# Ordering of the GpSimd constant fills for the V staging buffer and the key operand in the set-up phase of a fused attention and FFN kernel

A Trainium2 kernel in raw Bass, reviewed for correctness before it was run.

## The reference

~~~python
import numpy as np
import jax
import jax.numpy as jnp
def _softmax(x, axis=-1):
    return jax.nn.softmax(x, axis=axis)
def _gelu(x):
    return jax.nn.gelu(x, approximate=True)
def _silu(x):
    return jax.nn.silu(x)
def _sigmoid(x):
    return jax.nn.sigmoid(x)
def _layernorm(x, axis=-1, eps=1e-05):
    m = jnp.mean(x, axis=axis, keepdims=True)
    v = jnp.var(x, axis=axis, keepdims=True)
    return (x - m) / jnp.sqrt(v + eps)
def _scatter_add(tgt, idx, src, axis=0):
    return tgt.at[idx].add(src)
def _segment_sum(src, seg, n):
    return jax.ops.segment_sum(src, seg, n)
kernel_name = 'mk_sandwich_d1_jaxref_r8_39612c'
def setup_inputs(seed: int=0):
    np.random.seed(seed)
    _w = jnp.asarray
    def _L0_attn_setup():
        import jax, jax.numpy as jnp
        import numpy as np
        from math import sqrt
        EMBED = 128
        HEADS = 16
        key = jax.random.key(seed)
        k1, k2, k3, k4, k5 = jax.random.split(key, 5)
        x = jax.random.normal(k1, (2, 256, EMBED), dtype=jnp.float32)
        s = 1.0 / sqrt(EMBED)
        W_qkv = jax.random.normal(k2, (EMBED, 3 * EMBED), dtype=jnp.float32) * s
        b_qkv = jax.random.normal(k3, (3 * EMBED,), dtype=jnp.float32) * 0.01
        W_out = jax.random.normal(k4, (EMBED, EMBED), dtype=jnp.float32) * s
        b_out = jax.random.normal(k5, (EMBED,), dtype=jnp.float32) * 0.01
        return {'x': x, 'W_qkv': W_qkv, 'b_qkv': b_qkv, 'W_out': W_out, 'b_out': b_out}
    _L0_attn_in = _L0_attn_setup()
    def _L0_ffn_setup():
        import jax, jax.numpy as jnp
        import numpy as np
        D_MODEL = 128
        EXPANSION = 4
        D_HIDDEN = D_MODEL * EXPANSION
        NUM_STAGES = int(np.log2(D_HIDDEN))
        def butterfly(y, weights, dim):
            lead = y.shape[:-1]
            for stage in range(weights.shape[0]):
                s = 2 ** stage
                nb = dim // (2 * s)
                yr = y.reshape(*lead, nb, 2, s)
                a = yr[..., 0, :]
                b = yr[..., 1, :]
                w = weights[stage].reshape(nb, s, 2, 2)
                na = w[..., 0, 0] * a + w[..., 0, 1] * b
                nb2 = w[..., 1, 0] * a + w[..., 1, 1] * b
                y = jnp.stack([na, nb2], axis=-2).reshape(*lead, dim)
            return y
        key = jax.random.key(seed)
        ks = jax.random.split(key, 6)
        B, S = (4, 256)
        x = jax.random.normal(ks[0], (B, S, D_MODEL), jnp.float32)
        W_exp = jax.random.normal(ks[1], (D_MODEL, D_HIDDEN), jnp.float32) * 0.02
        b_exp = jnp.zeros((D_HIDDEN,), jnp.float32)
        up_weights = jax.random.normal(ks[2], (NUM_STAGES, D_HIDDEN // 2, 2, 2), jnp.float32) * 0.02
        up_bias = jnp.zeros((D_HIDDEN,), jnp.float32)
        down_weights = jax.random.normal(ks[3], (NUM_STAGES, D_HIDDEN // 2, 2, 2), jnp.float32) * 0.02
        W_con = jax.random.normal(ks[4], (D_HIDDEN, D_MODEL), jnp.float32) * 0.02
        b_con = jnp.zeros((D_MODEL,), jnp.float32)
        down_bias = jnp.zeros((D_MODEL,), jnp.float32)
        return dict(x=x, W_exp=W_exp, b_exp=b_exp, up_weights=up_weights, up_bias=up_bias, down_weights=down_weights, W_con=W_con, b_con=b_con, down_bias=down_bias)
    _L0_ffn_in = _L0_ffn_setup()
    _d = {'L0_attn_x': _L0_attn_in['x'], 'L0_attn_W_qkv': _L0_attn_in['W_qkv'], 'L0_attn_b_qkv': _L0_attn_in['b_qkv'], 'L0_attn_W_out': _L0_attn_in['W_out'], 'L0_attn_b_out': _L0_attn_in['b_out'], 'L0_ffn_W_exp': _L0_ffn_in['W_exp'], 'L0_ffn_b_exp': _L0_ffn_in['b_exp'], 'L0_ffn_up_weights': _L0_ffn_in['up_weights'], 'L0_ffn_up_bias': _L0_ffn_in['up_bias'], 'L0_ffn_down_weights': _L0_ffn_in['down_weights'], 'L0_ffn_W_con': _L0_ffn_in['W_con'], 'L0_ffn_b_con': _L0_ffn_in['b_con'], 'L0_ffn_down_bias': _L0_ffn_in['down_bias']}
    _x0 = _d['L0_attn_x']
    _d['L0_attn_x'] = jax.random.normal(jax.random.fold_in(jax.random.key(seed), 1), (4, 1024, 128), dtype=_x0.dtype)
    del _x0
    return _d
def reference(L0_attn_x, L0_attn_W_qkv, L0_attn_b_qkv, L0_attn_W_out, L0_attn_b_out, L0_ffn_W_exp, L0_ffn_b_exp, L0_ffn_up_weights, L0_ffn_up_bias, L0_ffn_down_weights, L0_ffn_W_con, L0_ffn_b_con, L0_ffn_down_bias):
    def _L0_attn_ref(x, W_qkv, b_qkv, W_out, b_out):
        import jax, jax.numpy as jnp
        import numpy as np
        from math import sqrt
        EMBED = 128
        HEADS = 16
        B, N, E = x.shape
        H = HEADS
        d = E // H
        qkv = x @ W_qkv + b_qkv
        q, k, v = jnp.split(qkv, 3, axis=2)
        q = q.reshape(B, N, H, d)
        k = k.reshape(B, N, H, d)
        v = v.reshape(B, N, H, d)
        energy = jnp.einsum('bqhe,bkhe->bqhk', q, k)
        attn = jax.nn.softmax(energy, axis=-1) / sqrt(E)
        out = jnp.einsum('bihv,bvhd->bihd', attn, v)
        out = out.reshape(B, N, E)
        return out @ W_out + b_out
    def _L0_ffn_ref(x, W_exp, b_exp, up_weights, up_bias, down_weights, W_con, b_con, down_bias):
        import jax, jax.numpy as jnp
        import numpy as np
        D_MODEL = 128
        EXPANSION = 4
        D_HIDDEN = D_MODEL * EXPANSION
        NUM_STAGES = int(np.log2(D_HIDDEN))
        def butterfly(y, weights, dim):
            lead = y.shape[:-1]
            for stage in range(weights.shape[0]):
                s = 2 ** stage
                nb = dim // (2 * s)
                yr = y.reshape(*lead, nb, 2, s)
                a = yr[..., 0, :]
                b = yr[..., 1, :]
                w = weights[stage].reshape(nb, s, 2, 2)
                na = w[..., 0, 0] * a + w[..., 0, 1] * b
                nb2 = w[..., 1, 0] * a + w[..., 1, 1] * b
                y = jnp.stack([na, nb2], axis=-2).reshape(*lead, dim)
            return y
        h = jnp.einsum('bsd,dh->bsh', x, W_exp) + b_exp
        h = butterfly(h, up_weights, D_HIDDEN)
        h = jax.nn.gelu(h + up_bias, approximate=False)
        h = butterfly(h, down_weights, D_HIDDEN)
        y = jnp.einsum('bsh,hd->bsd', h, W_con) + b_con
        return y + down_bias
    x = L0_attn_x
    x = x + _layernorm(_L0_attn_ref(_layernorm(x, axis=-1), L0_attn_W_qkv, L0_attn_b_qkv, L0_attn_W_out, L0_attn_b_out), axis=-1)
    x = x + _layernorm(_L0_ffn_ref(_layernorm(x, axis=-1), L0_ffn_W_exp, L0_ffn_b_exp, L0_ffn_up_weights, L0_ffn_up_bias, L0_ffn_down_weights, L0_ffn_W_con, L0_ffn_b_con, L0_ffn_down_bias), axis=-1)
    return x
_drawn_inputs = setup_inputs
def setup_inputs(seed=0):
    import zlib
    import numpy as np
    out = dict(_drawn_inputs(seed))
    spreads = {'L0_ffn_b_exp': (0.0, 0.1),
     'L0_ffn_up_bias': (0.0, 0.1),
     'L0_ffn_b_con': (0.0, 0.1),
     'L0_ffn_down_bias': (0.0, 0.1)}
    factors = {'L0_attn_b_qkv': 2.925}
    for name, (base, spread) in spreads.items():
        noise = np.random.default_rng([zlib.crc32(name.encode()), seed]).standard_normal(out[name].shape)
        drawn = base * np.exp(spread * noise) if base else spread * noise
        out[name] = jnp.asarray(drawn.astype(out[name].dtype))
    for name, factor in factors.items():
        out[name] = (out[name] * factor).astype(out[name].dtype)
    return out
~~~

## The kernel before

This version failed with a data race:

~~~text
RaceCondition: Serialization hazard (Pool instruction with Q7 core 4 writing SBUF partitions 64-79 then Pool instruction with Q7 core 0 writing SBUF partitions 64-79): the earlier instruction is Pool instruction #14 and engine Pool is only synchronized with Pool instructions through #10 when the current instruction issues; two Q7 cores both reading, or both writing, the same 16 SBUF partitions at the same time can corrupt data and hang the Pool engine (seen on trn2 hardware). Make the Pool engine wait for the earlier instruction's completion before it issues the current one.
Earlier instruction:
I-500 :  PL Memset out=[dt.float32@vst_set:[[2304, 128], [1, 2304]]] mode=Const constant=1093993715  update:S[vones_ready]++1
Current instruction:
I-501 :  PL Memset out=[dt.bfloat16@kx_set+524288:[[8192, 32], [1, 8192]]] mode=Const constant=16256  update:S[ones_cleared]++1
~~~

~~~python
import math
from contextlib import ExitStack
import numpy as np
import concourse.bass as bass
from concourse import mybir
FP32 = mybir.dt.float32
BF16 = mybir.dt.bfloat16
ALU = mybir.AluOpType
ACT = mybir.ActivationFunctionType
AX = mybir.AxisListType
P = 128
B, N, E = 4, 1024, 128
H = 16
D = E // H
HG = 4
NG = H // HG
GROUPS = B * NG
KT = N // P
TILES = B * KT
QH = N // 2
QT = QH // P
UNITS = GROUPS * 2
PARTS = 3
PROD = PARTS * PARTS * D
ROWS = PROD + PARTS
VW = D + 1
HID = 512
HC = HID // P
STAGES = int(math.log2(HID))
EPS = 1e-5
MW = 96
LEAD = 12
STEPS = KT
TB = 512
BT = TB // P
BLOCKS = B * N // TB
def attention_ffn_kernel(nc, x, w_qkv, b_qkv, w_out, b_out, w_exp, b_exp, up_w, up_b, down_w,
                         w_con, b_con, down_b, out):
    q_dram = nc.dram_tensor("q_parts", (GROUPS, PARTS, D * HG, N), BF16, kind="Internal").ap()
    k_dram = nc.dram_tensor("k_parts", (GROUPS, PARTS, D * HG, N), BF16, kind="Internal").ap()
    v_dram = nc.dram_tensor("v_ones", (GROUPS, P, KT * HG * VW), FP32, kind="Internal").ap()
    o_dram = nc.dram_tensor("o_sums", (GROUPS, 2, HG * VW, QH), FP32, kind="Internal").ap()
    ctx = ExitStack()
    with ctx:
        def sb(name, shape, dt=FP32):
            return ctx.enter_context(nc.sbuf_tensor(name, shape, dt))
        def sem(name):
            return ctx.enter_context(nc.semaphore(name))
        wqkv = sb("wqkv", [P, 3 * E])
        wqk = sb("wqk", [P, 2, E])
        brow = sb("brow", [1, 3 * E])
        brow_qk = sb("brow_qk", [1, 2, E])
        bqk = sb("bqk", [P, 2])
        bv = sb("bv", [P, E])
        wout = sb("wout", [P, E])
        bout = sb("bout", [P, E])
        wexp = sb("wexp", [P, HID])
        wcon = sb("wcon", [P, HC, E])
        bexp = sb("bexp", [1, HID])
        upb = sb("upb", [1, HID])
        bcon = sb("bcon", [P, E])
        bdown = sb("bdown", [P, E])
        bffn = sb("bffn", [P, E])
        ident = sb("ident", [P, P])
        ident_bf = sb("ident_bf", [P, P], BF16)
        one = sb("one", [1, 1])
        neghalf = sb("neghalf", [P, KT])
        eps_c = sb("eps_c", [P, KT])
        carrier = sb("carrier", [P, 1])
        wst = sb("wst", [P, 2, 4 * HID // 2])
        up_y = sb("up_y", [P, 2, HID])
        dn_y = sb("dn_y", [P, 2, HID])
        row_y = sb("row_y", [1, 2, HID])
        bf_t = sb("bf_t", [P, 2, HID])
        wdn = sb("wdn", [P, HC, E])
        bup = sb("bup", [P, HC])
        x_all = sb("x_all", [P, TILES, E])
        stats = sb("stats", [P, KT, 6])
        mv = sb("mv", [P, KT, 2])
        veps = sb("veps", [P, KT])
        rstd = sb("rstd", [P, KT])
        qx = sb("qx", [P, 2, 2, HG, QH], BF16)
        kx = sb("kx", [P, 2, HG, N], BF16)
        vg = sb("vg", [P, 2, KT, HG, VW])
        pr = sb("pr", [P, 4, 2, QH])
        mx = sb("mx", [P, HG * QT, 2])
        negm = sb("negm", [P, HG * QT])
        mres = sb("mres", [P, HG * QT])
        mparts = sb("mparts", [P, MW], BF16)
        mrow = sb("mrow", [PARTS * HG * QT, P], BF16)
        osb = sb("osb", [P, 2, QH])
        xn = sb("xn", [P, KT, E])
        xt = sb("xt", [P, N])
        qkf = sb("qkf", [P, 2, N])
        qkr = sb("qkr", [P, 2, N])
        qkp = sb("qkp", [P, 2, PARTS, 2, N], BF16)
        vst = sb("vst", [P, 2, NG, KT, HG, VW])
        o_in = sb("o_in", [2 * HG * VW, 2, 2, TB])
        rec = sb("rec", [P, BT * H])
        att = sb("att", [P, BT, E])
        att_t = sb("att_t", [P, TB])
        yb = sb("yb", [P, BT, E])
        st3 = sb("st3", [P, BT, 6])
        mv3 = sb("mv3", [P, BT, 2])
        ve3 = sb("ve3", [P, BT])
        rs3 = sb("rs3", [P, BT])
        x1 = sb("x1", [P, 2, BT, E])
        x1n = sb("x1n", [P, BT, E])
        x1t = sb("x1t", [P, 2, TB])
        gt = qkf[:, :, :].rearrange("p w (c t) -> p (w c) t", t=TB)
        y2 = sb("y2", [P, BT, E])
        res = sb("res", [P, 2, BT, E])
        ps = ctx.enter_context(nc.psum_tensor("ps", [P, 8, 512], FP32))
        ps_bf = ps[:, 7, :].bitcast(BF16)
        w_attn_loaded = sem("w_attn_loaded")
        w_ffn_loaded = sem("w_ffn_loaded")
        x_loaded = [sem(f"x_loaded{s}") for s in range(2)]
        consts_ready = sem("consts_ready")
        ones_cleared = sem("ones_cleared")
        perm_ready = sem("perm_ready")
        setup_mm = sem("setup_mm")
        setup_copied = sem("setup_copied")
        stats_ready = sem("stats_ready")
        mv_ready = sem("mv_ready")
        veps_ready = sem("veps_ready")
        rstd_ready = sem("rstd_ready")
        xn_ready = sem("xn_ready")
        xt_mm = sem("xt_mm")
        xt_ready = sem("xt_ready")
        qkv_mm = sem("qkv_mm")
        qkf_ready = sem("qkf_ready")
        v_copied = sem("v_copied")
        part1_ready = sem("part1_ready")
        res1_ready = sem("res1_ready")
        part2_ready = sem("part2_ready")
        part3_ready = sem("part3_ready")
        parts_stored = [sem(f"parts_stored{s}") for s in range(2)]
        kq_loaded = [sem(f"kq_loaded{s}") for s in range(2)]
        v_loaded = [sem(f"v_loaded{s}") for s in range(2)]
        max_scores = sem("max_scores")
        max_read = sem("max_read")
        mchain = sem("mchain")
        m_transposed = sem("m_transposed")
        m_copied = sem("m_copied")
        m_rows_loaded = sem("m_rows_loaded")
        exp_scores = sem("exp_scores")
        exp_done = sem("exp_done")
        pv_done = sem("pv_done")
        o_cleared = sem("o_cleared")
        o_copied = sem("o_copied")
        o_stored = [sem(f"o_stored{s}") for s in range(2)]
        bf_loaded = [sem(f"bf_loaded{s}") for s in range(2)]
        bf_step = sem("bf_step")
        ffn_mm = sem("ffn_mm")
        ffn_w_ready = sem("ffn_w_ready")
        o_in_loaded = [sem(f"o_in_loaded{s}") for s in range(2)]
        o_tr = sem("o_tr")
        rec_ready = sem("rec_ready")
        att_ready = sem("att_ready")
        att_tr = sem("att_tr")
        att_t_ready = sem("att_t_ready")
        y_mm = sem("y_mm")
        dch = sem("dch")
        ln_mv = sem("ln_mv")
        ln_veps = sem("ln_veps")
        ln_rstd = sem("ln_rstd")
        x1n_ready = sem("x1n_ready")
        x1_tr = sem("x1_tr")
        x1t_ready = sem("x1t_ready")
        h_mm = sem("h_mm")
        gelu_done = sem("gelu_done")
        y2_mm = sem("y2_mm")
        y2_read = sem("y2_read")
        res_ready = sem("res_ready")
        vones_ready = sem("vones_ready")
        res_stored = [sem(f"res_stored{s}") for s in range(2)]
        block = ctx.enter_context(nc.Block())
        N_ATTN_W, N_FFN_W = 5, 6
        STORES = 2 * PARTS + 1
        KQ = 16 * (2 * PARTS + PARTS * PARTS)
        MROW = 16 * PARTS
        OST = 16 * HG
        CH = 5
        STEP_IT = 4 * STEPS
        TURNS = UNITS * STEPS // STEP_IT
        BF_STEPS = 3 * 3 * STAGES + 2
        @block.sync
        def _(sp):
            for b in range(2):
                sp.dma_start(x_all[:, b * KT:(b + 1) * KT, :],
                             x[b].rearrange("(t p) e -> p t e", p=P)).then_inc(x_loaded[b], 16)
            sp.dma_start(wqkv[:, :], w_qkv).then_inc(w_attn_loaded, 16)
            sp.dma_start(brow[:, :], b_qkv.rearrange("(o n) -> o n", o=1)).then_inc(w_attn_loaded, 16)
            sp.dma_start(bv[:, :], b_qkv[2 * E:].partition_broadcast(P)).then_inc(w_attn_loaded, 16)
            sp.dma_start(wout[:, :], w_out).then_inc(w_attn_loaded, 16)
            sp.dma_start(bout[:, :], b_out.partition_broadcast(P)).then_inc(w_attn_loaded, 16)
            for b in range(2):
                sp.wait_ge(x_loaded[b], 16)
                sp.dma_start(x_all[:, (b + 2) * KT:(b + 3) * KT, :],
                             x[b + 2].rearrange("(t p) e -> p t e", p=P)).then_inc(x_loaded[b], 16)
            with sp.Fori(0, B // 2) as it:
                for s in range(2):
                    bt = it * 2 + s
                    sp.wait_ge(part1_ready, bt + 1)
                    sp.wait_ge(part2_ready, bt + 1)
                    sp.wait_ge(part3_ready, bt + 1)
                    for w, dst in ((0, q_dram), (1, k_dram)):
                        for i in range(PARTS):
                            sp.dma_start(dst[bass.ds(bt * NG, NG), i, :, :],
                                         qkp[:, s, i, w, :]).then_inc(parts_stored[s], 16)
                    sp.wait_ge(v_copied, bt + 1)
                    sp.dma_start(v_dram[bass.ds(bt * NG, NG), :, :].rearrange("g p f -> p g f"),
                                 vst[:, s].rearrange("p g t h c -> p g (t h c)")).then_inc(parts_stored[s], 16)
            for s in range(2):
                sp.wait_ge(parts_stored[s], 16 * STORES * (B // 2))
            sp.wait_ge(ones_cleared, 1)
            def load_group(slot, group):
                for j in range(PARTS):
                    r = j * PARTS * D
                    for half in range(2):
                        sp.dma_start(qx[r:r + PARTS * D, slot, half, :, :],
                                     q_dram[bass.ds(group, 1), :, :, half * QH:(half + 1) * QH]
                                     .rearrange("o i (e h) t -> (o i e) h t", h=HG)).then_inc(kq_loaded[slot], 16)
                    for i in range(PARTS):
                        sp.dma_start(kx[r + i * D:r + (i + 1) * D, slot].rearrange("r h t -> r (h t)"),
                                     k_dram[bass.ds(group, 1), j].rearrange("o (e h) t -> (o e) (h t)", h=HG)
                                     ).then_inc(kq_loaded[slot], 16)
            def load_v(slot, group):
                sp.dma_start(vg[:, slot].rearrange("p t h c -> p (t h c)"),
                             v_dram[bass.ds(group, 1)].rearrange("o p f -> (o p) f")).then_inc(v_loaded[slot], 16)
            def load_m_rows(turn, du):
                sp.wait_ge(m_copied, turn * 4 + du + 1)
                slot, half = (du // 2) % 2, du % 2
                for i in range(PARTS):
                    sp.dma_start(qx[PROD + i:PROD + i + 1, slot, half, :, :].rearrange("o h t -> o (h t)"),
                                 mrow[i * HG * QT:(i + 1) * HG * QT, :]).then_inc(m_rows_loaded, 16)
            def store_o(turn, du):
                half = du % 2
                sp.wait_ge(o_copied, turn * 4 + du + 1)
                for h in range(HG):
                    sp.dma_start(o_dram[bass.ds(turn * 2 + du // 2, 1), half, h * VW:(h + 1) * VW, :]
                                 .rearrange("o c t -> (o c) t"),
                                 osb[32 * h:32 * h + VW, half, :]).then_inc(o_stored[half], 16)
            def turn_dmas(turn, last):
                load_m_rows(turn, 1)
                store_o(turn, 0)
                load_m_rows(turn, 2)
                if not last:
                    sp.wait_ge(exp_scores, turn * 2 * STEP_IT + STEP_IT)
                    load_group(0, turn * 2 + 2)
                store_o(turn, 1)
                if not last:
                    sp.wait_ge(pv_done, turn * STEP_IT + STEP_IT // 2)
                    load_v(0, turn * 2 + 2)
                load_m_rows(turn, 3)
                store_o(turn, 2)
                if not last:
                    load_m_rows(turn, 4)
                    sp.wait_ge(exp_scores, turn * 2 * STEP_IT + 2 * STEP_IT)
                    load_group(1, turn * 2 + 3)
                store_o(turn, 3)
                if not last:
                    sp.wait_ge(pv_done, turn * STEP_IT + STEP_IT)
                    load_v(1, turn * 2 + 3)
            load_group(0, 0)
            load_group(1, 1)
            load_v(0, 0)
            load_v(1, 1)
            load_m_rows(0, 0)
            with sp.Fori(0, TURNS - 1) as turn:
                turn_dmas(turn, False)
            turn_dmas(TURNS - 1, True)
            def load_o(bt, half):
                for j in range(2):
                    sp.dma_start(o_in[:, half, j, :],
                                 o_dram[bass.ds(bt * NG + 2 * j, 2), half, :, :]).then_inc(o_in_loaded[half], 16)
            def store_res(bt, half):
                sp.wait_ge(res_ready, bt * 2 + half + 1)
                sp.dma_start(out[bass.ds(bt, 1), half * TB:(half + 1) * TB, :]
                             .rearrange("o (t p) e -> p (o t) e", p=P), res[:, half, :, :]
                             ).then_inc(res_stored[half], 16)
            for half in range(2):
                sp.wait_ge(o_stored[half], OST * GROUPS)
            for half in range(2):
                load_o(0, half)
            with sp.Fori(0, B - 1) as bt:
                for half in range(2):
                    sp.wait_ge(o_tr, bt * 2 + half + 1)
                    load_o(bt + 1, half)
                    store_res(bt, half)
            for half in range(2):
                store_res(B - 1, half)
            for half in range(2):
                sp.wait_ge(res_stored[half], 16 * B)
        @block.gpsimd
        def _(pool):
            nc.gpsimd.memset(ident[:, :], 0.0).then_inc(consts_ready, 1)
            nc.gpsimd.memset(ident_bf[:, :], 0.0).then_inc(consts_ready, 1)
            nc.gpsimd.memset(one[:, :], 1.0).then_inc(consts_ready, 1)
            nc.gpsimd.memset(neghalf[:, :], -0.5).then_inc(consts_ready, 1)
            nc.gpsimd.memset(eps_c[:, :], EPS).then_inc(consts_ready, 1)
            nc.gpsimd.memset(mparts[:, PARTS * HG * QT:], 0.0).then_inc(consts_ready, 1)
            pool.wait_ge(consts_ready, 6)
            for m in (ident, ident_bf):
                nc.gpsimd.affine_select(out=m[:, :], in_=m[:, :], compare_op=ALU.not_equal, fill=1.0,
                                        base=0, pattern=[[-1, P]], channel_multiplier=1).then_inc(consts_ready, 1)
            nc.gpsimd.memset(vst[:, :, :, :, :, :].rearrange("p s g t h c -> p (s g t h c)"),
                             math.sqrt(E)).then_inc(vones_ready, 1)
            nc.gpsimd.memset(kx[64:96, :, :, :].rearrange("p s h t -> p (s h t)"), 1.0).then_inc(ones_cleared, 1)
            with pool.Fori(0, B) as bt:
                pool.wait_ge(mv_ready, bt + 1)
                nc.gpsimd.tensor_tensor(veps[:, :], mv[:, :, 1], eps_c[:, :], ALU.add).then_inc(veps_ready, 1)
                pool.wait_ge(veps_ready, bt + 1)
                nc.gpsimd.tensor_tensor(rstd[:, :], veps[:, :], neghalf[:, :], ALU.pow).then_inc(rstd_ready, 1)
            steps = [0]
            def then(ins):
                ins.then_inc(bf_step, 1)
                steps[0] += 1
                pool.wait_ge(bf_step, steps[0])
            def butterfly(y_in, y_out, w, stride, rows, transposed):
                nb = HID // (2 * stride)
                y = y_in.rearrange("p (n r j) -> p n r j", r=2, j=stride)
                wv = w.rearrange("p (n j c) -> p n c j", j=stride, c=4)
                shape = [rows, nb, 2, stride]
                for r in range(2):
                    c = slice(2 * r, 2 * r + 2) if transposed else slice(r, r + 3, 2)
                    then(nc.gpsimd.tensor_tensor(
                        bf_t[0:rows, r, :].rearrange("p (n o j) -> p n o j", o=2, j=stride),
                        y[:, :, r:r + 1, :].to_broadcast(shape), wv[:, :, c, :], ALU.mult))
                then(nc.gpsimd.tensor_tensor(y_out, bf_t[0:rows, 0, :], bf_t[0:rows, 1, :], ALU.add))
            def load_stage(n):
                w, stage = (up_w, n) if n < STAGES else (down_w, 2 * STAGES - 1 - n)
                pool.dma_start(wst[:, n % 2, :],
                               w[stage].rearrange("k o i -> (k o i)").partition_broadcast(P)
                               ).then_inc(bf_loaded[n % 2], 16)
            load_stage(0)
            load_stage(1)
            pool.wait_ge(w_ffn_loaded, 16 * N_FFN_W)
            pool.wait_ge(setup_copied, 2)
            for n in range(2 * STAGES):
                pool.wait_ge(bf_loaded[n % 2], 16 * (n // 2 + 1))
                w = wst[:, n % 2, :]
                k = n % STAGES
                if n < STAGES:
                    butterfly(wexp[:, :] if k == 0 else up_y[:, (k + 1) % 2, :], up_y[:, k % 2, :], w,
                              2 ** k, P, False)
                    butterfly(bexp[:, :] if k == 0 else row_y[:, (k + 1) % 2, :], row_y[:, k % 2, :], w[0:1, :],
                              2 ** k, 1, False)
                else:
                    butterfly(dn_y[:, (k + 1) % 2, :], dn_y[:, k % 2, :], w, 2 ** (STAGES - 1 - k), P, True)
                if n + 2 < 2 * STAGES:
                    load_stage(n + 2)
            then(nc.gpsimd.tensor_tensor(row_y[:, 1, :], row_y[:, 0, :], upb[:, :], ALU.add))
            then(nc.gpsimd.tensor_tensor(bffn[:, :], bcon[:, :], bdown[:, :], ALU.add))
            assert steps[0] == BF_STEPS
            with pool.Fori(0, 3 * BLOCKS) as n:
                pool.wait_ge(ln_mv, n + 1)
                nc.gpsimd.tensor_tensor(ve3[:, :], mv3[:, :, 1], eps_c[:, 0:BT], ALU.add).then_inc(ln_veps, 1)
                pool.wait_ge(ln_veps, n + 1)
                nc.gpsimd.tensor_tensor(rs3[:, :], ve3[:, :], neghalf[:, 0:BT], ALU.pow).then_inc(ln_rstd, 1)
        @block.scalar
        def _(act):
            act.dma_start(wexp[:, :], w_exp).then_inc(w_ffn_loaded, 16)
            act.dma_start(wcon[:, :, :], w_con.rearrange("(c p) e -> p c e", p=P)).then_inc(w_ffn_loaded, 16)
            act.dma_start(bexp[:, :], b_exp.rearrange("(o n) -> o n", o=1)).then_inc(w_ffn_loaded, 16)
            act.dma_start(upb[:, :], up_b.rearrange("(o n) -> o n", o=1)).then_inc(w_ffn_loaded, 16)
            act.dma_start(bcon[:, :], b_con.partition_broadcast(P)).then_inc(w_ffn_loaded, 16)
            act.dma_start(bdown[:, :], down_b.partition_broadcast(P)).then_inc(w_ffn_loaded, 16)
            act.wait_ge(setup_mm, 2)
            nc.scalar.copy(dn_y[:, 1, :], ps[:, 1, :]).then_inc(setup_copied, 1)
            with act.Fori(0, B // 2) as it:
                for s in range(2):
                    bt = it * 2 + s
                    for b in range(2):
                        act.wait_ge(xt_mm, bt * 2 + b + 1)
                        nc.scalar.copy(xt[:, b * 512:(b + 1) * 512], ps[:, b, :]).then_inc(xt_ready, 1)
                    act.wait_ge(qkf_ready, bt + 1)
                    act.wait_ge(parts_stored[s], it * (16 * STORES))
                    nc.scalar.copy(qkp[:, s, 0, :, :], qkf[:, :, :]).then_inc(part1_ready, 1)
                    act.wait_ge(res1_ready, bt + 1)
                    nc.scalar.copy(qkp[:, s, 1, :, :], qkr[:, :, :]).then_inc(part2_ready, 1)
            def copy_o(turn, du):
                act.wait_ge(pv_done, turn * STEP_IT + STEPS * (du + 1))
                act.wait_ge(o_stored[du % 2], turn * (2 * OST) + (du // 2) * OST)
                nc.scalar.copy(osb[:, du % 2, :], ps[:, 6, :]).then_inc(o_copied, 1)
            def weights(turn):
                for s in range(STEP_IT):
                    if s % STEPS == 1 and s > 1:
                        copy_o(turn, s // STEPS - 1)
                    for j in range(2):
                        n = 2 * s + j
                        act.wait_ge(exp_scores, turn * 2 * STEP_IT + n + 1)
                        if j == 0:
                            act.wait_ge(pv_done, turn * STEP_IT + max(s - 1, 0))
                        nc.scalar.activation(pr[:, n % 4, :, :], ps[:, 2 + 2 * j:4 + 2 * j, :],
                                             ACT.Exp).then_inc(exp_done, 1)
                copy_o(turn, 3)
            act.wait_ge(o_cleared, 1)
            with act.Fori(0, TURNS - 1) as turn:
                weights(turn)
            weights(TURNS - 1)
            act.wait_ge(ffn_mm, 2)
            nc.scalar.copy(wdn[:, :, :], ps[:, 5, :]).then_inc(ffn_w_ready, 1)
            nc.scalar.copy(bup[:, :], ps[:, 6, 0:HC]).then_inc(ffn_w_ready, 1)
            act.wait_ge(ffn_w_ready, 2)
            def copy_att(t):
                act.wait_ge(att_tr, t + 1)
                nc.scalar.copy(att_t[:, :], ps[:, 2, :]).then_inc(att_t_ready, 1)
            def copy_x1(t, s):
                act.wait_ge(x1_tr, t + 1)
                nc.scalar.copy(x1t[:, s, :], ps[:, 4, :]).then_inc(x1t_ready, 1)
            def gelu(t, c):
                act.wait_ge(h_mm, t * HC + c + 1)
                nc.scalar.activation(gt[:, c, :], ps[:, 5 + c % 2, :], ACT.Gelu,
                                     bias=bup[:, c:c + 1]).then_inc(gelu_done, 1)
            def block_act(t, s, last):
                gelu(t, 0)
                gelu(t, 1)
                if not last:
                    copy_att(t + 1)
                gelu(t, 2)
                gelu(t, 3)
                if not last:
                    copy_x1(t + 1, 1 - s)
            copy_att(0)
            copy_x1(0, 0)
            with act.Fori(0, BLOCKS // 2 - 1) as i:
                for s in range(2):
                    block_act(i * 2 + s, s, False)
            block_act(BLOCKS - 2, 0, False)
            block_act(BLOCKS - 1, 1, True)
        @block.vector
        def _(dve):
            dve.wait_ge(w_attn_loaded, 16 * N_ATTN_W)
            for w in range(2):
                nc.vector.tensor_copy(wqk[:, w, :].rearrange("p (g e h) -> p g e h", e=D, h=HG),
                                      wqkv[:, w * E:(w + 1) * E].rearrange("p (g h e) -> p g e h", e=D, h=HG)
                                      ).then_inc(perm_ready, 1)
                nc.vector.tensor_copy(brow_qk[:, w, :].rearrange("p (g e h) -> p g e h", e=D, h=HG),
                                      brow[:, w * E:(w + 1) * E].rearrange("p (g h e) -> p g e h", e=D, h=HG)
                                      ).then_inc(perm_ready, 1)
            dve.wait_ge(setup_mm, 1)
            nc.vector.tensor_copy(bqk[:, :], ps[:, 0, 0:2]).then_inc(setup_copied, 1)
            dve.wait_ge(setup_copied, 2)
            dve.wait_ge(vones_ready, 1)
            with dve.Fori(0, B // 2) as it:
                for s in range(2):
                    bt = it * 2 + s
                    dve.wait_ge(x_loaded[s], (it + 1) * 16)
                    for t in range(KT):
                        last = nc.vector.bn_stats(stats[:, t, :],
                                                  x_all[:, bass.ds(bt * KT + t, 1), :].rearrange("p o e -> p (o e)"))
                    last.then_inc(stats_ready, 1)
                    dve.wait_ge(stats_ready, bt + 1)
                    nc.vector.tensor_copy(carrier[:, :], stats[:, 0, 0:1])
                    for t in range(KT):
                        last = nc.vector.bn_aggr(mv[:, t, :], stats[:, t, :])
                    last.then_inc(mv_ready, 1)
                    dve.wait_ge(rstd_ready, bt + 1)
                    dve.wait_ge(mv_ready, bt + 1)
                    for t in range(KT):
                        last = nc.vector.tensor_scalar(xn[:, t, :],
                                                       x_all[:, bass.ds(bt * KT + t, 1), :].rearrange("p o e -> p (o e)"),
                                                       mv[:, t, 0:1], rstd[:, t:t + 1], ALU.subtract, ALU.mult)
                    last.then_inc(xn_ready, 1)
                    dve.wait_ge(qkv_mm, bt * 2 + 1)
                    for w in range(2):
                        last = nc.vector.tensor_scalar_add(qkf[:, w, :].rearrange("p (b n) -> p b n", b=2),
                                                           ps[:, 2 + 2 * w:4 + 2 * w, :], bqk[:, w:w + 1])
                    last.then_inc(qkf_ready, 1)
                    dve.wait_ge(qkv_mm, bt * 2 + 2)
                    dve.wait_ge(parts_stored[s], it * (16 * STORES))
                    for t in range(KT):
                        last = nc.vector.tensor_tensor(
                            vst[:, s, :, t, :, 0:D],
                            ps[:, 6 + t // 4, (t % 4) * P:(t % 4 + 1) * P].rearrange("p (g h e) -> p g h e", h=HG, e=D),
                            bv[:, :].rearrange("p (g h e) -> p g h e", h=HG, e=D), ALU.add)
                    last.then_inc(v_copied, 1)
                    dve.wait_ge(part1_ready, bt + 1)
                    nc.vector.tensor_tensor(qkr[:, :, :], qkf[:, :, :], qkp[:, s, 0, :, :],
                                            ALU.subtract).then_inc(res1_ready, 1)
                    dve.wait_ge(part2_ready, bt + 1)
                    dve.wait_ge(res1_ready, bt + 1)
                    nc.vector.tensor_tensor(qkp[:, s, 2, :, :], qkr[:, :, :], qkp[:, s, 1, :, :],
                                            ALU.subtract).then_inc(part3_ready, 1)
            nc.vector.memset(ps[:, 6, :], 0.0).then_inc(o_cleared, 1)
            def split_maxima(turn, du):
                done = [turn * (4 * CH) + du * CH]
                def then(ins, wait=True):
                    ins.then_inc(mchain, 1)
                    done[0] = done[0] + 1
                    if wait:
                        dve.wait_ge(mchain, done[0])
                dve.wait_ge(max_read, (turn * 4 + du + 1) * (4 * STEPS))
                then(nc.vector.tensor_reduce(negm[:, :], mx[:, :, :], AX.X, ALU.max, negate=True))
                then(nc.vector.tensor_copy(mparts[:, 0 * HG * QT:1 * HG * QT], negm[:, :]))
                then(nc.vector.tensor_tensor(mres[:, :], negm[:, :], mparts[:, 0 * HG * QT:1 * HG * QT], ALU.subtract))
                then(nc.vector.tensor_copy(mparts[:, 1 * HG * QT:2 * HG * QT], mres[:, :]))
                then(nc.vector.tensor_tensor(mparts[:, 2 * HG * QT:3 * HG * QT], mres[:, :], mparts[:, 1 * HG * QT:2 * HG * QT], ALU.subtract), False)
            def copy_m(turn, du):
                dve.wait_ge(m_transposed, turn * 4 + du + 1)
                nc.vector.tensor_copy(mrow[:, :], ps_bf[0:PARTS * HG * QT, 0:P]).then_inc(m_copied, 1)
            def maxima(turn, c):
                r = c % STEPS
                for j in range(2):
                    for half in range(2):
                        dve.wait_ge(max_scores, turn * (4 * STEP_IT) + 4 * c + 2 * j + half + 1)
                        col = (r // 2) * QT + (r % 2) * 2 + j
                        nc.vector.tensor_reduce(mx[:, col, half:half + 1], ps[:, half, :], AX.X,
                                                ALU.max).then_inc(max_read, 1)
                if r == STEPS - 1:
                    split_maxima(turn, c // STEPS)
                if r == 0 and c > 0:
                    copy_m(turn, c // STEPS - 1)
            for c in range(LEAD):
                maxima(0, c)
            with dve.Fori(0, TURNS - 1) as turn:
                for s in range(STEP_IT):
                    maxima(turn, s + LEAD)
            for s in range(STEP_IT - LEAD):
                maxima(TURNS - 1, s + LEAD)
            copy_m(TURNS - 1, 3)
            def chain(base):
                done = [base]
                def then(ins):
                    ins.then_inc(dch, 1)
                    done[0] = done[0] + 1
                    dve.wait_ge(dch, done[0])
                return then
            def normalise(y, dst, then, n):
                for t in range(BT):
                    last = nc.vector.bn_stats(st3[:, t, :], y[:, t, :])
                then(last)
                nc.vector.tensor_copy(carrier[:, :], st3[:, 0, 0:1])
                for t in range(BT):
                    last = nc.vector.bn_aggr(mv3[:, t, :], st3[:, t, :])
                last.then_inc(ln_mv, 1)
                dve.wait_ge(ln_mv, n + 1)
                dve.wait_ge(ln_rstd, n + 1)
                for t in range(BT):
                    last = nc.vector.tensor_scalar(dst[:, t, :], y[:, t, :], mv3[:, t, 0:1], rs3[:, t:t + 1],
                                                   ALU.subtract, ALU.mult)
                return last
            def front(t, s, base, n):
                then = chain(base)
                dve.wait_ge(o_tr, t + 1)
                o = ps[:, 0:2, 0:2 * H * VW].rearrange("p k (t c) -> p k t c", c=VW)
                r = rec[:, :].rearrange("p (k t) -> p k t", k=2)
                then(nc.vector.reciprocal(r, o[:, :, :, D]))
                nc.vector.tensor_tensor(att[:, :, :].rearrange("p (k t) (h d) -> p k (t h) d", k=2, d=D),
                                        o[:, :, :, 0:D], r.unsqueeze(3).to_broadcast([P, 2, 2 * H, D]),
                                        ALU.mult).then_inc(att_ready, 1)
                dve.wait_ge(y_mm, t + 1)
                then(nc.vector.tensor_tensor(yb[:, :, :], ps[:, 3, :].rearrange("p (t e) -> p t e", e=E),
                                             bout[:, :].unsqueeze(1).to_broadcast([P, BT, E]), ALU.add))
                then(normalise(yb, yb, then, n))
                then(nc.vector.tensor_tensor(x1[:, s, :, :], yb[:, :, :], x_all[:, bass.ds(t * BT, BT), :],
                                             ALU.add))
                normalise(x1[:, s], x1n, then, n + 1).then_inc(x1n_ready, 1)
            def back(t, s, base, n, use):
                then = chain(base)
                dve.wait_ge(y2_mm, t + 1)
                ins = nc.vector.tensor_tensor(y2[:, :, :], ps[:, 7, :].rearrange("p (t e) -> p t e", e=E),
                                              bffn[:, :].unsqueeze(1).to_broadcast([P, BT, E]), ALU.add)
                ins.then_inc(y2_read, 1)
                dve.wait_ge(y2_read, t + 1)
                then(normalise(y2, y2, then, n))
                dve.wait_ge(res_stored[s], use * 16)
                nc.vector.tensor_tensor(res[:, s, :, :], y2[:, :, :], x1[:, s, :, :],
                                        ALU.add).then_inc(res_ready, 1)
            FRONT, BACK = 6, 2
            def block_dve(t, s, last, use):
                base = t * (FRONT + BACK) + FRONT
                if not last:
                    front(t + 1, 1 - s, base, t * 3 + 2)
                    back(t, s, base + FRONT, t * 3 + 4, use)
                else:
                    back(t, s, base, t * 3 + 2, use)
            front(0, 0, 0, 0)
            dve.wait_ge(bf_step, BF_STEPS)
            with dve.Fori(0, BLOCKS // 2 - 1) as i:
                for s in range(2):
                    block_dve(i * 2 + s, s, False, i)
            block_dve(BLOCKS - 2, 0, False, BLOCKS // 2 - 1)
            block_dve(BLOCKS - 1, 1, True, BLOCKS // 2 - 1)
        @block.tensor
        def _(pe):
            pe.wait_ge(perm_ready, 4)
            pe.wait_ge(consts_ready, 8)
            for w in range(2):
                last = nc.tensor.matmul(ps[:, 0, w:w + 1], brow_qk[0:1, w, :], one[:, :], start=True, stop=True)
            last.then_inc(setup_mm, 1)
            pe.wait_ge(w_ffn_loaded, 16 * N_FFN_W)
            for c in range(HC):
                last = nc.tensor.transpose(ps[:, 1, c * P:(c + 1) * P], wcon[:, c, :], ident[:, :])
            last.then_inc(setup_mm, 1)
            pe.wait_ge(setup_copied, 2)
            with pe.Fori(0, B) as bt:
                pe.wait_ge(xn_ready, bt + 1)
                for t in range(KT):
                    last = nc.tensor.transpose(ps[:, t // 4, (t % 4) * P:(t % 4 + 1) * P], xn[:, t, :], ident[:, :])
                    if t % 4 == 3:
                        last.then_inc(xt_mm, 1)
                pe.wait_ge(xt_ready, bt * 2 + 2)
                pe.wait_ge(qkf_ready, bt)
                for w in range(2):
                    for b in range(2):
                        last = nc.tensor.matmul(ps[:, 2 + 2 * w + b, :], wqk[:, w, :], xt[:, b * 512:(b + 1) * 512],
                                                start=True, stop=True)
                last.then_inc(qkv_mm, 1)
                pe.wait_ge(v_copied, bt)
                for t in range(KT):
                    last = nc.tensor.matmul(ps[:, 6 + t // 4, (t % 4) * P:(t % 4 + 1) * P],
                                            xt[:, t * P:(t + 1) * P], wqkv[:, 2 * E:3 * E], start=True, stop=True)
                last.then_inc(qkv_mm, 1)
            pe.wait_ge(qkf_ready, B)
            pe.wait_ge(v_copied, B)
            pe.wait_ge(o_cleared, 1)
            def transpose_m(turn, du):
                pe.wait_ge(mchain, turn * (4 * CH) + (du + 1) * CH)
                nc.tensor.transpose(ps_bf[0:MW, 0:P], mparts[:, :],
                                    ident_bf[:, :]).then_inc(m_transposed, 1)
            def max_tile(turn, c, j):
                r, slot = c % STEPS, (c // (2 * STEPS)) % 2
                if c % (2 * STEPS) == 0 and j == 0:
                    pe.wait_ge(kq_loaded[slot], (turn + c // STEP_IT + 1) * KQ)
                h, qt = r // 2, (r % 2) * 2 + j
                qhalf = (c // STEPS) % 2
                for half in range(2):
                    n = 4 * c + 2 * j + half
                    if n > 1:
                        pe.wait_ge(max_read, turn * (4 * STEP_IT) + n - 1)
                    nc.tensor.matmul(ps[:, half, :], qx[0:PROD, slot, qhalf, h, qt * P:(qt + 1) * P],
                                     kx[0:PROD, slot, h, half * 512:(half + 1) * 512],
                                     start=True, stop=True).then_inc(max_scores, 1)
                if r == 0 and j == 1 and c > 0:
                    transpose_m(turn, c // STEPS - 1)
            def score_pair(turn, s, j):
                slot, half, kt = s // (2 * STEPS), s // STEPS % 2, s % STEPS
                if kt == 0 and j == 0:
                    pe.wait_ge(m_rows_loaded, (turn * 4 + s // STEPS + 1) * MROW)
                pe.wait_ge(exp_done, turn * (2 * STEP_IT) + max(2 * s + j - 1, 0))
                for h in range(2):
                    last = nc.tensor.matmul(ps[:, 2 + 2 * j + h, :], kx[0:ROWS, slot, 2 * j + h, kt * P:(kt + 1) * P],
                                            qx[0:ROWS, slot, half, 2 * j + h, :],
                                            start=True, stop=True)
                last.then_inc(exp_scores, 1)
            def weigh_v(turn, s):
                slot, kt = s // (2 * STEPS), s % STEPS
                pe.wait_ge(exp_done, turn * (2 * STEP_IT) + 2 * s + 2)
                if s % (2 * STEPS) == 0:
                    pe.wait_ge(v_loaded[slot], (turn + 1) * 16)
                if kt == 0:
                    pe.wait_ge(o_copied, turn * 4 + s // STEPS)
                for h in range(HG):
                    last = nc.tensor.matmul(ps[32 * h:32 * h + VW, 6, :], vg[:, slot, kt, h, :],
                                            pr[:, 2 * (s % 2) + h // 2, h % 2, :],
                                            start=(kt == 0), stop=(kt == STEPS - 1))
                last.then_inc(pv_done, 1)
            def turn_pe(turn, last_turn):
                for s in range(STEP_IT):
                    ahead = not last_turn or s + LEAD < STEP_IT
                    end = s == STEP_IT - 1
                    score_pair(turn, s, 0)
                    if ahead and not end:
                        max_tile(turn, s + LEAD, 0)
                    score_pair(turn, s, 1)
                    if ahead and not end:
                        max_tile(turn, s + LEAD, 1)
                    if last_turn and s + LEAD == STEP_IT:
                        transpose_m(turn, 3)
                    if s > 0:
                        weigh_v(turn, s - 1)
                    if ahead and end:
                        max_tile(turn, s + LEAD, 0)
                        max_tile(turn, s + LEAD, 1)
                weigh_v(turn, STEP_IT - 1)
            for c in range(LEAD):
                max_tile(0, c, 0)
                max_tile(0, c, 1)
            with pe.Fori(0, TURNS - 1) as turn:
                turn_pe(turn, False)
            turn_pe(TURNS - 1, True)
            pe.wait_ge(bf_step, BF_STEPS)
            pe.wait_ge(exp_done, 2 * STEP_IT * TURNS)
            pe.wait_ge(o_copied, UNITS)
            pe.wait_ge(max_read, 4 * STEP_IT * TURNS)
            pe.wait_ge(m_copied, UNITS)
            for c in range(HC):
                last = nc.tensor.transpose(ps[:, 5, c * P:(c + 1) * P], dn_y[:, 0, c * P:(c + 1) * P], ident[:, :])
            last.then_inc(ffn_mm, 1)
            for c in range(HC):
                last = nc.tensor.matmul(ps[:, 6, c:c + 1], row_y[0:1, 1, c * P:(c + 1) * P], one[:, :],
                                        start=True, stop=True)
            last.then_inc(ffn_mm, 1)
            def untranspose(t, s, use):
                pe.wait_ge(o_in_loaded[s], (use + 1) * 32)
                rows = 2 * HG * VW
                for tt in range(BT):
                    for j in range(2):
                        c = (tt % 2) * 2 * rows + j * rows
                        last = nc.tensor.transpose(ps[:, tt // 2, c:c + rows], o_in[:, s, j, tt * P:(tt + 1) * P],
                                                   ident[0:rows, 0:rows])
                last.then_inc(o_tr, 1)
            def transpose_att(t):
                pe.wait_ge(att_ready, t + 1)
                for tt in range(BT):
                    last = nc.tensor.transpose(ps[:, 2, tt * P:(tt + 1) * P], att[:, tt, :], ident[:, :])
                last.then_inc(att_tr, 1)
            def project_out(t):
                pe.wait_ge(att_t_ready, t + 1)
                for tt in range(BT):
                    last = nc.tensor.matmul(ps[:, 3, tt * P:(tt + 1) * P], att_t[:, tt * P:(tt + 1) * P], wout[:, :],
                                            start=True, stop=True)
                last.then_inc(y_mm, 1)
            def transpose_x1(t):
                pe.wait_ge(x1n_ready, t + 1)
                for tt in range(BT):
                    last = nc.tensor.transpose(ps[:, 4, tt * P:(tt + 1) * P], x1n[:, tt, :], ident[:, :])
                last.then_inc(x1_tr, 1)
            def hidden(t, s, c):
                if c == 0:
                    pe.wait_ge(x1t_ready, t + 1)
                pe.wait_ge(gelu_done, t * HC + max(c - 1, 0))
                nc.tensor.matmul(ps[:, 5 + c % 2, :], up_y[:, 0, c * P:(c + 1) * P], x1t[:, s, :],
                                 start=True, stop=True).then_inc(h_mm, 1)
            def contract(t):
                pe.wait_ge(gelu_done, t * HC + HC)
                pe.wait_ge(y2_read, t)
                for tt in range(BT):
                    for c in range(HC):
                        last = nc.tensor.matmul(ps[:, 7, tt * P:(tt + 1) * P], gt[:, c, tt * P:(tt + 1) * P],
                                                wdn[:, c, :], start=(c == 0), stop=(c == HC - 1))
                last.then_inc(y2_mm, 1)
            def block_pe(t, s, last, use):
                if not last:
                    untranspose(t + 1, 1 - s, use)
                hidden(t, s, 0)
                hidden(t, s, 1)
                if not last:
                    transpose_att(t + 1)
                hidden(t, s, 2)
                hidden(t, s, 3)
                if not last:
                    project_out(t + 1)
                contract(t)
                if not last:
                    transpose_x1(t + 1)
            untranspose(0, 0, 0)
            transpose_att(0)
            project_out(0)
            transpose_x1(0)
            pe.wait_ge(ffn_w_ready, 2)
            with pe.Fori(0, BLOCKS // 2 - 1) as i:
                block_pe(i * 2, 0, False, i)
                block_pe(i * 2 + 1, 1, False, i + 1)
            block_pe(BLOCKS - 2, 0, False, BLOCKS // 2 - 1)
            block_pe(BLOCKS - 1, 1, True, 0)
    return nc
NAMES = ["L0_attn_x", "L0_attn_W_qkv", "L0_attn_b_qkv", "L0_attn_W_out", "L0_attn_b_out", "L0_ffn_W_exp",
         "L0_ffn_b_exp", "L0_ffn_up_weights", "L0_ffn_up_bias", "L0_ffn_down_weights", "L0_ffn_W_con",
         "L0_ffn_b_con", "L0_ffn_down_bias"]
def kernel(**inputs):
    import concourse.bacc as bacc
    from concourse.bass_utils import run_bass_kernel_spmd
    nc = bacc.Bacc("TRN2", target_bir_lowering=False, num_devices=1)
    arrays, args = {}, []
    for name in NAMES:
        a = np.ascontiguousarray(inputs[name])
        arrays[name] = a
        args.append(nc.dram_tensor(name, a.shape, mybir.dt.from_np(a.dtype), kind="ExternalInput").ap())
    out = nc.dram_tensor("out", (B, N, E), FP32, kind="ExternalOutput").ap()
    attention_ffn_kernel(nc, *args, out)
    got = run_bass_kernel_spmd(nc, [arrays], core_ids=[0])
    return got.results[0]["out"]
~~~

## The change

The set-up phase fills `vst` with sqrt(E), so that the ninth column of each head's V block yields the scaled softmax denominator. It also fills rows 64–95 of `kx` with 1.0, so that rows 72–74 add the negated maximum to the scores. The `kx` fill starts at partition 64, so different Q7 cores serve those partitions than in the full-height fills. The revision makes the Pool engine wait for each of the two fills to complete before it issues its next instruction.

~~~diff
--- before.py
+++ after.py
@@ -305,9 +305,11 @@
                 nc.gpsimd.affine_select(out=m[:, :], in_=m[:, :], compare_op=ALU.not_equal, fill=1.0,
                                         base=0, pattern=[[-1, P]], channel_multiplier=1).then_inc(consts_ready, 1)
             nc.gpsimd.memset(vst[:, :, :, :, :, :].rearrange("p s g t h c -> p (s g t h c)"),
                              math.sqrt(E)).then_inc(vones_ready, 1)
+            pool.wait_ge(vones_ready, 1)
             nc.gpsimd.memset(kx[64:96, :, :, :].rearrange("p s h t -> p (s h t)"), 1.0).then_inc(ones_cleared, 1)
+            pool.wait_ge(ones_cleared, 1)
             with pool.Fori(0, B) as bt:
                 pool.wait_ge(mv_ready, bt + 1)
                 nc.gpsimd.tensor_tensor(veps[:, :], mv[:, :, 1], eps_c[:, :], ALU.add).then_inc(veps_ready, 1)
                 pool.wait_ge(veps_ready, bt + 1)
~~~

## The check

The check is the build for the chip, then a run in the instruction-level simulator with its race detector on. The run must end, and the outputs must be finite and agree with the reference within bounds. The ways it can end:

A. it passes
B. a data race: two accesses to the same memory (SBUF, PSUM or DRAM) that nothing orders, a PSUM bank conflict among them
C. a semaphore race: a wait that different increments can meet, or an increment or clear that is not ordered with a wait and can change what the wait sees
D. deadlock or hang: instructions wait on each other for ever, whether the build finds the cycle, the simulator stops, or the run times out
E. NaN or inf turns up in an output or on the way
F. wrong values: finite, but they differ from the reference by more than the check allows
G. a read of memory that was never written or still holds another tile's data, or an access out of bounds
H. the build refuses the kernel: no space, an operand or instruction that the hardware rules do not allow, or a check of the builder such as low-precision accumulation
I. the chip stops the program with an error

## The review, before the run

**The reported hazard.** Core 4 writes partitions 64–79 in the `vst` fill, and core 0 writes them in the `kx` fill. `pool.wait_ge(vones_ready, 1)` now stands between the two, and the only increment is the `vst` fill's own. Each Q7 core takes its work in order, so completion on all eight cores also covers the two `affine_select` instructions before it. The Pool clock therefore moves past #14 before I-501 issues.

**The hazard after it.** The `kx` fill must not overlap a later full-height Pool instruction. `pool.wait_ge(ones_cleared, 1)` closes that. Every other Pool instruction starts at partition 0, either with 128 rows or with one row on core 0, so the core-to-partition map does not change again. The butterfly steps also wait on `bf_step` one at a time.

**New deadlock or semaphore race.** Both semaphores get exactly one increment, from instructions that depend on nothing later, and neither is cleared. DVE waits on `vones_ready` before it writes `vst`. SP waits on `ones_cleared` before it loads `kx` rows 64–71. PE inherits the ones rows through `kq_loaded`.

**Phase 1.** SP stores 7 transfers per slot and trip, and `parts_stored` waits are `it * 112`, then 224 at the end. No later transfer on that semaphore can be issued before the wait is met. `qkf`, `qkr`, `xt` and `xn` are each rewritten only after a wait that follows their last reader.

**Phase 2 counts.** TURNS is 8 and STEP_IT is 32.
- Max matmuls are 48 + 7·128 + 80 = 1024, which equals `4 * STEP_IT * TURNS`. DVE reads the same number.
- `m_rows_loaded` gets 48 per unit. The load for unit n+1 needs a transpose that PE issues four steps after its wait for unit n, so the two loads cannot fill each other's count.
- `kq_loaded` gets 240 per group, and the reload waits for all score pairs of that slot. By then the max tiles of that slot are also done.
- `pr` has four pair slots. Reuse is guarded by `pv_done` at `s - 1`.

**PSUM.** Banks 0–1 hold maxima, 2–5 scores, 6 the PV sums and 7 the transposed maxima. PE writes a bank again only after `max_read`, `exp_done`, `o_copied` or the DVE chain through `mchain`. The four PV groups share bank 6 but sit in different 32-partition quadrants. By the Trainium skill's "PSUM — Partial Sum Buffer" page, their starting matmuls therefore do not clear one another's bits. Bank 6 is zeroed first, so the full-height `copy_o` reads no unwritten data.

**Phase 3 counts.** Each front takes 6 `dch` steps and each back takes 2, and the last base is 7·8 + 6 = 62, as counted. Layer-norm indices run 0–23 against `3 * BLOCKS` = 24 Pool trips. `o_in_loaded` uses 32 per load, and `res_stored` ends at 64. SP issues `load_o(bt + 1, 0)` before it blocks on `store_res(bt, 0)`, so PE is not starved. `gt` aliases `qkf` only after all phase 1 readers are done.

**Layouts and values.** The product rows are 3·3·8 = 72, and rows 72–74 carry the three bf16 parts of the negated maximum. The `vst` constant sqrt(128) gives softmax/sqrt(E) after the reciprocal. The butterfly weight slices match `w[o, r]` going up and `w[r, o]` for the transposed down pass. `BF_STEPS` is 81 + 2 = 83. The folded FFN weights are tiny (roughly 1e-16) but well within fp32 range, and the FFN biases dominate that branch.

**Space.** The SBUF sum is about 201.5 KiB per partition, under the roughly 208 KiB usable. The earlier version already built with the same tensors.

**Least trusted place.** The earlier run stopped during set-up, so the three main phases get no support from that message. Among them, the interleaved SP transfers in `turn_dmas` deserve the least trust. Their order was walked at s = 4, 12, 15, 20, 28 and 31, and no cycle appeared.

Chances: A 87%, B 5%, C 2%, D 2%, E 0.5%, F 2%, G 0.5%, H 0.5%, I 0.5%.

Forecast: A

## The result

The version failed with a data race.

~~~text
RaceCondition: Single-core race (core 0)
WRITE(y2) without proper synchronization with prior op READ(y2) which is DVE instruction #1715, but this WRITE is only synchronized with DVE instructions through #1714.
Prior Instruction I-2937 : DVE TensorTensor wait:S[res_stored0]>=48 out=[dt.float32@res_set:[[1024, 128], [1, 512]]] in=[dt.float32@y2_set:[[512, 128], [1, 512]], dt.float32@x1_set:[[1024, 128], [1, 512]]] op=AluOpType.add  update:S[res_ready]++1
Current Instruction I-2939 : DVE TensorTensor wait:S[y2_mm]>=8 out=[dt.float32@y2_set:[[512, 128], [1, 512]]] in=[dt.float32@ps_set+3584:[[4096, 128], [1, 512]], dt.float32@bffn_set:[[128, 128], [0, 4], [1, 128]]] op=AluOpType.add  update:S[y2_read]++1
~~~

## The repair

A later version passed the same check. Against the failing version:

~~~diff
--- before.py
+++ after.py
@@ -561,6 +561,7 @@
                 normalise(x1[:, s], x1n, then, n + 1).then_inc(x1n_ready, 1)
             def back(t, s, base, n, use):
                 then = chain(base)
+                dve.wait_ge(res_ready, t)
                 dve.wait_ge(y2_mm, t + 1)
                 ins = nc.vector.tensor_tensor(y2[:, :, :], ps[:, 7, :].rearrange("p (t e) -> p t e", e=E),
                                               bffn[:, :].unsqueeze(1).to_broadcast([P, BT, E]), ALU.add)
~~~

## Why

**The lines.** `back` starts by overwriting `y2`: `ins = nc.vector.tensor_tensor(y2[:, :, :], ps[:, 7, :]...`. It ends by reading it: `nc.vector.tensor_tensor(res[:, s, :, :], y2[:, :, :], x1[:, s, :, :], ALU.add).then_inc(res_ready, 1)`. `y2` is a single buffer (`sb("y2", [P, BT, E])`), so each call of `back` overwrites what the previous call read last. The failing version has no DVE wait on `res_ready`. Only SP waits on it, in `store_res`.

**Why most trips are ordered.** `block_dve(t, ...)` runs `front(t + 1, ...)` and then `back(t, ...)` unless `last` is set. Between the closing add of `back(t - 1)` and the opening write of `back(t)` there is therefore a whole `front`. Its first `then(nc.vector.reciprocal(...))` makes DVE wait for a DVE instruction later than that add, and by then the add has finished. Nothing in `front` mentions `y2`. The protection is incidental.

**Where it is missing.** BLOCKS is 4·1024/512 = 8. The last two calls are `block_dve(BLOCKS - 2, 0, False, ...)`, which is `front(7)` then `back(6)`, and `block_dve(BLOCKS - 1, 1, True, ...)`, which is `back(7)` alone. No `front` separates `back(6)` from `back(7)`.

The message fits this pair exactly:
- The prior instruction waits for `res_stored0` >= 48. That is s = 0 with use = 3, so it is the closing add of `back(6)`, DVE instruction #1715.
- The current instruction waits for `y2_mm` >= 8, so it is the opening write of `back(7)`.
- DVE's last wait on its own work is the `then(normalise(y2, y2, then, n))` of `back(6)`, at `dch` 62. It covers the instruction just before the add, which fits "through #1714".

**Why `y2_mm` does not help.** `contract(7)` waits for `gelu_done` and for `y2_read` >= 7. That `y2_read` increment comes from the opening write of `back(6)`, before the add. The GELU chain leads back through `x1t_ready` to `x1n_ready` in `front(7)`, which comes earlier still. `y2_mm` can therefore reach 8 with the add unfinished. The other waits in `back(7)`, on `y2_read`, `dch`, `ln_mv`, `ln_rstd` and `res_stored[1]`, all come after the write.

**The repair.** `dve.wait_ge(res_ready, t)` at the head of `back` is the whole difference, and the later version passed. `res_ready` is incremented once per `back`, only by the closing add, so the value t means that the adds of blocks 0 to t−1 are complete. For t = 7 it orders the pair in the message. For t = 0 it passes at once, and for t = 1 to 6 it repeats what `front` already ensured. It cannot deadlock by itself, because every increment it needs precedes it in DVE's own order. It supplies the missing order and does not merely silence the check.

**What has nothing to do with it.** The two Pool waits of the reviewed change concern `vst` and `kx` only. The Pool message did not return and the run went on to the last blocks. `back` and `block_dve` are the same in the version before, whose run stopped earlier, at the Pool hazard.

**Not settled.** The failing run stopped at the race, so whether its output would have been wrong is not shown. Placing the wait only in the `last` branch should be enough for this pair (not run).

## On a chip

Nothing shown settles it. The Trainium skill's "VectorE: DVE Perf Modes" page reports stale data for a same-engine read-after-write with no semaphore, but this is a write after a read, for which the page gives no measurement. By the code, the order of the two accesses to `y2` rests on the engine's own pipeline behaviour and on when `y2_mm` happens to arrive.

## The review in hindsight

The Pool analysis held as far as the run shows: with both waits in place the Pool message did not return. The review also said rightly that the earlier stop left the three main phases without support.

The miss is in "Phase 3 counts". The step reads "Each front takes 6 `dch` steps and each back takes 2, and the last base is 7·8 + 6 = 62, as counted." That shows the `dch` values to be consistent. It does not ask what each wait protects. `y2` is never mentioned, so its reuse by the next `back` was taken as ordered without a check.

Two things in the code would have shown it. A search for waits on `res_ready` finds only SP's `store_res`, so no DVE wait names DVE's own last read of `y2`. And `block_dve` with `last` set omits `front`, which leaves the add of `back(6)` directly before the write of `back(7)` with only `y2_mm` between. Following `contract(7)` back to `y2_read` >= 7 shows that this wait reaches only the start of `back(6)`.

The distrust went to `turn_dmas`, whose walk looked for a cycle. The last blocks of phase 3 were not walked in that way.

## What to carry to other kernels

When a checker stops early in a kernel, fixing that message may let the run reach code that was not tested before, so review the untested part as if it were new. For each single-buffered tile, name the last read of one trip and the first write of the next, and find the wait between them, on the same engine too. Do this separately for the peeled last trip: a stage skipped there may have been the only thing that kept the order. A cross-engine wait counts for an engine that reads the tile only if its chain covers the completion of that engine's last read, and the last read on each engine that reads the tile must be covered.
